# A change to a kernel

A Trainium2 kernel in Tile for eight cores. Each change is traced through the code before it is run; then its result is given, and at the end why.

## The inputs

From the reference program:

~~~python
kernel_name = 'mk_seq_postln_d1_jaxref_r4_49c945'
_drawn_inputs = setup_float32
def setup_float32(seed: int=0):
    np.random.seed(seed)
    _w = jnp.asarray
    def _L0_attn_setup():
        import jax, jax.numpy as jnp
        import numpy as np
        DIM_MODEL = 512
        DQK = 64
        DV = 64
        NUM_HEADS = 32
        NUM_GROUPS = 8
        H_PER_G = NUM_HEADS // NUM_GROUPS
        ROPE_THETA = 10000.0
        RMS_EPS = 1e-06
        def _rope(x):
            d = x.shape[-1]
            s = x.shape[-2]
            inv_freq = 1.0 / ROPE_THETA ** (jnp.arange(0, d, 2, dtype=jnp.float32) / d)
            ang = jnp.arange(s, dtype=jnp.float32)[:, None] * inv_freq[None, :]
            cos, sin = (jnp.cos(ang), jnp.sin(ang))
            x1, x2 = (x[..., :d // 2], x[..., d // 2:])
            return jnp.concatenate([x1 * cos - x2 * sin, x2 * cos + x1 * sin], axis=-1)
        key = jax.random.key(0)
        k1, k2, k3 = jax.random.split(key, 3)
        b, s = (2, 512)
        concat = NUM_HEADS * DQK + NUM_GROUPS * (DQK + DV)
        x = jax.random.normal(k1, (b, s, DIM_MODEL), dtype=jnp.float32)
        w_in = jax.random.normal(k2, (concat, DIM_MODEL), dtype=jnp.float32) * DIM_MODEL ** (-0.5)
        w_out = jax.random.normal(k3, (DIM_MODEL, NUM_HEADS * DV), dtype=jnp.float32) * (NUM_HEADS * DV) ** (-0.5)
        rms_w = jnp.ones((DIM_MODEL,), dtype=jnp.float32)
        return {'x': x, 'w_in': w_in, 'w_out': w_out, 'rms_w': rms_w}
    _L0_attn_in = _L0_attn_setup()
    def _L0_ffn_setup():
        import jax, jax.numpy as jnp
        import numpy as np
        def ternary_quantize(t, threshold, scale):
            return jnp.where(t > threshold, scale, jnp.where(t < -threshold, -scale, 0.0)).astype(t.dtype)
        key = jax.random.key(0)
        k1, k2, k3 = jax.random.split(key, 3)
        B, S, D = (4, 1024, 512)
        x = jax.random.normal(k1, (B, S, D), dtype=jnp.float32)
        weight = jax.random.normal(k2, (D, D), dtype=jnp.float32) * 0.02
        rram_variation = jax.random.normal(k3, (D, D), dtype=jnp.float32) * 0.05
        return {'x': x, 'weight': weight, 'rram_variation': rram_variation}
    _L0_ffn_in = _L0_ffn_setup()
    _d = {'L0_attn_x': _L0_attn_in['x'], 'L0_attn_w_in': _L0_attn_in['w_in'], 'L0_attn_w_out': _L0_attn_in['w_out'], 'L0_attn_rms_w': _L0_attn_in['rms_w'], 'L0_ffn_weight': _L0_ffn_in['weight'], 'L0_ffn_rram_variation': _L0_ffn_in['rram_variation']}
    _x0 = _d['L0_attn_x']
    _d['L0_attn_x'] = jax.random.normal(jax.random.fold_in(jax.random.key(0), 1), (2, 1024, 512), dtype=_x0.dtype)
    del _x0
    return _d
def setup_float32(seed=0):
    import zlib
    import numpy as np
    out = dict(_drawn_inputs(seed))
    spreads = {'L0_attn_rms_w': (1.0, 0.2)}
    factors = {}
    for name, (base, spread) in spreads.items():
        noise = np.random.default_rng([zlib.crc32(name.encode()), seed]).standard_normal(out[name].shape)
        drawn = base * np.exp(spread * noise) if base else spread * noise
        out[name] = jnp.asarray(drawn.astype(out[name].dtype))
    for name, factor in factors.items():
        out[name] = (out[name] * factor).astype(out[name].dtype)
    return out
def setup_inputs():
    return {k: jnp.asarray(v).astype(jnp.bfloat16) for k, v in setup_float32(0).items()}
~~~

## The kernel

This version passes the check below.

~~~python
import numpy as np
import ml_dtypes
from concourse import mybir, bass
from concourse.libnrt import (PhysicalAddress, get_dma_mask_from_physical, logical_to_physical_core_id)
ET = mybir.EngineType
AF = mybir.ActivationFunctionType
OP = mybir.AluOpType
BF = mybir.dt.bfloat16
F32 = mybir.dt.float32
bf16 = ml_dtypes.bfloat16
def input_shard_spec():
    return {
        "L0_attn_x": ("core_a", None, None),
        "L0_attn_w_out": (None, ("core_b", "hbm")),
    }
def _peer(arm, r):
    lg = arm.logical - arm.logical % 8 + r
    ph = logical_to_physical_core_id(lg, arm.node_id_4, trn_type="TRN2")
    pa = PhysicalAddress.from_phys(ph, node_id=arm.node_id_4)
    return pa, get_dma_mask_from_physical(int(arm) % 128, ph)
def _pick(mask, lo, n):
    e = [k for k in range(16) if mask >> k & 1]
    return sum(1 << k for k in e[lo:lo + n])
def _tables():
    d, s = 64, 1024
    inv = 1.0 / 10000.0 ** (np.arange(0, d, 2, dtype=np.float32) / d)
    ang = np.arange(s, dtype=np.float32)[:, None] * inv[None, :].astype(np.float32)
    cos, sin = np.cos(ang).T, np.sin(ang).T
    c = np.concatenate([cos] * 4, 0)
    sn = np.concatenate([-sin, sin, -sin, sin], 0)
    ident = np.eye(128, dtype=np.float32)
    rot = np.zeros((128, 128), np.float32)
    for m in range(128):
        rot[m ^ 32, m] = 1.0
    pair = 0.5 * (np.arange(128)[:, None] % 64 == np.arange(128)[None, :] % 64)
    return c.astype(bf16), sn.astype(bf16), np.concatenate([ident, rot, 2 * ident], 1).astype(bf16), pair.astype(np.float32)
def kernel(tc, ins, outs):
    nc = tc.nc
    x, w_in, w_out = ins["L0_attn_x"], ins["L0_attn_w_in"], ins["L0_attn_w_out"]
    rms_w, fw, fv = ins["L0_attn_rms_w"], ins["L0_ffn_weight"], ins["L0_ffn_rram_variation"]
    out = outs[0]
    tcos, tsin, tmat, tpair = _tables()
    dcos = nc.inline_tensor(tcos, name="tcos")
    dsin = nc.inline_tensor(tsin, name="tsin")
    dmat = nc.inline_tensor(tmat, name="tmat")
    dpair = nc.inline_tensor(tpair, name="tpair")
    def mm(o, l, r, start, stop):
        nc.tensor.matmul(o, lhsT=l, rhs=r, start=start, stop=stop, skip_group_check=True)
    with (
        tc.tile_pool(name="const", bufs=1) as cp,
        tc.tile_pool(name="work", bufs=2) as wp,
        tc.tile_pool(name="psS", bufs=2, space=bass.MemoryType.PSUM) as psS,
        tc.tile_pool(name="psO", bufs=2, space=bass.MemoryType.PSUM) as psO,
        tc.tile_pool(name="psM", bufs=2, space=bass.MemoryType.PSUM) as psM,
        tc.manual_schedule(),
    ):
        xT = cp.tile([128, 4, 1024], BF, name="xT")
        wraw = cp.tile([128, 4, 768], BF, name="wraw")
        rw = cp.tile([128, 4], BF, name="rw")
        mats = cp.tile([128, 384], BF, name="mats")
        ident, rotm, ident2 = mats[:, 0:128], mats[:, 128:256], mats[:, 256:384]
        cosT = cp.tile([128, 1024], BF, name="cosT")
        sinT = cp.tile([128, 1024], BF, name="sinT")
        nc.sync.dma_start_transpose(out=xT[:, :, 0:256], in_=x[0, 0:256, :])
        sq4 = nc.sync.partition_id() % 4
        nc.sync.dma_start_transpose(out=wraw[:, :, 512:640], in_=w_in[bass.ds(sq4 * 128 + 2048, 128), :])
        nc.sync.dma_start_transpose(out=wraw[:, :, 0:512], in_=w_in[bass.ds(sq4 * 512, 512), :])
        nc.sync.dma_start_transpose(out=wraw[:, :, 640:768], in_=w_in[bass.ds(sq4 * 128 + 2560, 128), :])
        nc.scalar.dma_start(out=rw[:], in_=rms_w[:].rearrange("(k p) -> p k", p=128))
        nc.scalar.dma_start(out=cosT[:, 0:256], in_=dcos[:, 0:256])
        nc.scalar.dma_start(out=sinT[:, 0:256], in_=dsin[:, 0:256])
        nc.scalar.dma_start(out=mats[:], in_=dmat[:, :])
        nc.scalar.preload_act_table_set("natural_log_exp_and_others")
        for b in range(1, 4):
            nc.sync.dma_start_transpose(out=xT[:, :, b * 256:(b + 1) * 256], in_=x[0, b * 256:(b + 1) * 256, :])
        nc.sync.dma_start(out=cosT[:, 256:1024], in_=dcos[:, 256:1024])
        nc.sync.dma_start(out=sinT[:, 256:1024], in_=dsin[:, 256:1024])
        woT = cp.tile([128, 4, 512], BF, name="woT")
        fT = cp.tile([128, 4, 512], BF, name="fT")
        vT = cp.tile([128, 4, 512], BF, name="vT")
        nc.sync.dma_start_transpose(out=woT[:], in_=w_out[:, :])
        nc.sync.dma_start_transpose(out=fT[:], in_=fw[:, :])
        nc.sync.dma_start_transpose(out=vT[:], in_=fv[:, :])
        pair = cp.tile([128, 128], F32, name="pair")
        nc.sync.dma_start(out=pair[:], in_=dpair[:, :])
        xres = [cp.tile([128, 512 if e == 0 else 256], BF, name=f"xres{e}") for e in range(3)]
        nc.sync.dma_start(out=xres[0][:], in_=x[0, bass.ds(sq4 * 128, 128), :])
        for e in (1, 2):
            for o in range(2):
                nc.sync.dma_start(out=xres[e][64 * o:64 * o + 64, :],
                                  in_=x[0, bass.ds(sq4 * 64 + 256 + 256 * e, 64), o * 256:(o + 1) * 256])
        eps5 = cp.tile([128, 1], F32, name="eps5")
        eps6 = cp.tile([128, 1], F32, name="eps6")
        nc.vector.memset(eps5[:], 1e-5)
        nc.vector.memset(eps6[:], 1e-6)
        ln33 = cp.tile([128, 1], F32, name="ln33")
        nc.vector.memset(ln33[:], float(np.log(0.33)))
        ones = cp.tile([128, 128], BF, name="ones")
        nc.vector.memset(ones[:], 1.0)
        v1 = cp.tile([128, 8, 2, 65], BF, name="v1")
        nc.vector.memset(v1[:, :, :, 64:65], 1.0)
        rcv = [cp.tile([128, 4, 512 if e == 0 else 256], BF, name=f"rcv{e}") for e in range(3)]
        g = [cp.tile([128, 8 if e == 0 else 4, 512], BF, name=f"g{e}") for e in range(3)]
        for e in range(3):
            nc.gpsimd.memset(g[e][:], 0.0)
        wT = cp.tile([128, 4, 768], BF, name="wT")
        qk = cp.tile([128, 5, 1024], BF, name="qk")
        ob = cp.tile([128, 8, 512], BF, name="ob")
        oT = cp.tile([128, 4, 1024], BF, name="oT")
        wfT = cp.tile([128, 4, 512], BF, name="wfT")
        def scale_w(part):
            for k in range(4):
                if part == "q":
                    o = wT[:, k, 0:512].rearrange("p (h g d) -> p g h d", h=4, g=2)
                    i = wraw[:, k, 0:512].rearrange("p (g h d) -> p g h d", h=4, g=2)
                else:
                    c = 512 if part == "k" else 640
                    o, i = wT[:, k, c:c + 128], wraw[:, k, c:c + 128]
                nc.vector.tensor_scalar(out=o, in0=i, scalar1=rw[:, k:k + 1], scalar2=None, op0=OP.mult)
        rb, cs, s4s, qss = {}, {}, {}, {}
        def prep0(b):
            bs = slice(b * 256, (b + 1) * 256)
            sq = wp.tile([128, 4, 256], BF, name="sq")
            nc.scalar.activation(out=sq[:], in_=xT[:, :, bs], func=AF.Square)
            s2 = wp.tile([128, 2, 256], BF, name="s2")
            nc.vector.tensor_tensor(out=s2[:], in0=sq[:, 0:2, :], in1=sq[:, 2:4, :], op=OP.add)
            s4 = wp.tile([128, 256], BF, name="s4")
            nc.vector.tensor_tensor(out=s4[:], in0=s2[:, 0, :], in1=s2[:, 1, :], op=OP.add)
            s4s[b] = s4
        def prep1(b):
            bs = slice(b * 256, (b + 1) * 256)
            s4 = s4s.pop(b)
            ps = psM.tile([128, 258], F32, name="pss", tag="M")
            mm(ps[:, 0:256], ones[:], s4[:], True, True)
            for j in range(2):
                mm(ps[:, 256 + j:257 + j], s4[:, j * 128:(j + 1) * 128], ones[:, 0:1], True, True)
            lr = wp.tile([128, 258], F32, name="lr")
            nc.scalar.activation(out=lr[:], in_=ps[:], func=AF.Ln, scale=1.0 / 512, bias=eps6[:])
            r = wp.tile([128, 258], F32, name="rb")
            nc.scalar.activation(out=r[:], in_=lr[:], func=AF.Exp, scale=-0.5)
            c = wp.tile([128, 2, 256], BF, name="cs")
            nc.vector.tensor_tensor(out=c[:, 0, :], in0=cosT[:, bs], in1=r[:, 0:256], op=OP.mult)
            nc.vector.tensor_tensor(out=c[:, 1, :], in0=sinT[:, bs], in1=r[:, 0:256], op=OP.mult)
            rb[b], cs[b] = r, c
        def feats(f):
            return slice(512, 640) if f == 0 else slice((f - 1) * 128, f * 128)
        def proj(b, f0, n):
            bs = slice(b * 256, (b + 1) * 256)
            ps = psM.tile([128, 512], F32, name="ps", tag="M")
            for j in range(n):
                for k in range(4):
                    mm(ps[:, j * 256:(j + 1) * 256], wT[:, k, feats(f0 + j)], xT[:, k, bs], k == 0, k == 3)
            if n == 1:
                for j in range(2):
                    for k in range(4):
                        mm(ps[:, 256 + j * 128:384 + j * 128], xT[:, k, b * 256 + j * 128:b * 256 + (j + 1) * 128],
                           wT[:, k, 640:768], k == 0, k == 3)
            m = n * 256
            qs = wp.tile([128, 512], BF, name="qs", bufs=3)
            nc.scalar.copy(out=qs[:, 0:m], in_=ps[:, 0:m])
            if n == 1:
                for j in range(2):
                    nc.vector.tensor_scalar(out=v1[:, 2 * b + j, :, 0:64],
                                            in0=ps[:, 256 + j * 128:384 + j * 128].rearrange("p (g d) -> p g d", g=2),
                                            scalar1=rb[b][:, 256 + j:257 + j], scalar2=None, op0=OP.mult)
            qss[b, f0] = qs
        def rope(b, f0, n):
            bs = slice(b * 256, (b + 1) * 256)
            m = n * 256
            qs = qss.pop((b, f0))
            pr = psM.tile([128, 512], F32, name="pr", tag="M")
            mm(pr[:, 0:m], rotm, qs[:, 0:m], True, True)
            c = cs[b]
            cb = c[:, 0, :].unsqueeze(1).to_broadcast([128, n, 256])
            sb = c[:, 1, :].unsqueeze(1).to_broadcast([128, n, 256])
            t1 = wp.tile([128, 2, 256], BF, name="t1")
            nc.vector.tensor_tensor(out=t1[:, 0:n], in0=qs[:, 0:m].rearrange("p (j t) -> p j t", j=n), in1=cb, op=OP.mult)
            t2 = wp.tile([128, 2, 256], BF, name="t2")
            nc.vector.tensor_tensor(out=t2[:, 0:n], in0=pr[:, 0:m].rearrange("p (j t) -> p j t", j=n), in1=sb, op=OP.mult)
            nc.vector.tensor_tensor(out=qk[:, f0:f0 + n, bs], in0=t1[:, 0:n], in1=t2[:, 0:n], op=OP.add)
        def block(b):
            return [lambda: proj(b, 0, 2), lambda: proj(b, 2, 2), lambda: rope(b, 0, 2), lambda: proj(b, 4, 1),
                    lambda: rope(b, 2, 2), lambda: rope(b, 4, 1)]
        def ffn_weights(a):
            t = wp.tile([128, 512], BF, name="ft")
            nc.vector.tensor_scalar(out=t[:], in0=fT[:, a, :], scalar1=0.2, scalar2=None, op0=OP.is_gt)
            u = wp.tile([128, 512], BF, name="fu")
            nc.vector.scalar_tensor_tensor(out=u[:], in0=fT[:, a, :], scalar=-0.2, in1=t[:], op0=OP.is_lt, op1=OP.subtract)
            t3 = wp.tile([128, 512], BF, name="ft3")
            nc.vector.tensor_scalar(out=t3[:], in0=vT[:, a, :], scalar1=-0.5, scalar2=None, op0=OP.mult)
            nc.vector.scalar_tensor_tensor(out=wfT[:, a, :], in0=u[:], scalar=0.3, in1=t3[:], op0=OP.mult, op1=OP.add)
        its = [(c, h, i) for c in range(4) for h in range(4) for i in range(c + 1)]
        P, po = {}, {}
        def qk_it(n):
            c, h, i = its[n]
            diag = i == 0
            pair = c if diag else i - 1
            s = psS.tile([128, 2, 512], F32, name="s", tag="S")
            for sub in range(2):
                kb = 2 * pair + sub
                q0 = 128 if diag and sub else 0
                for gg in range(2):
                    sl = slice(64 * gg, 64 * gg + 64)
                    mm(s[:, gg, sub * 256:sub * 256 + 256 - q0], qk[sl, 0, kb * 128:(kb + 1) * 128],
                       qk[sl, 1 + h, c * 256 + q0:(c + 1) * 256], True, True)
            m = 384 if diag else 512
            p = wp.tile([128, 2, 512], BF, name="p", bufs=5)
            nc.scalar.activation(out=p[:, :, 0:m], in_=s[:, :, 0:m], func=AF.Exp, scale=0.125)
            if diag:
                pd = p[:].rearrange("p g (s q) -> p g s q", s=2)[:, :, :, 0:128]
                nc.gpsimd.affine_select(out=pd, in_=pd, pattern=[[0, 2], [0, 2], [1, 128]], base=0,
                                        channel_multiplier=-1, compare_op=OP.is_ge, fill=0.0)
            P[n] = p
        def pv_it(n):
            c, h, i = its[n]
            diag = i == 0
            pair = c if diag else i - 1
            if diag:
                po[c, h] = psO.tile([128, 2, 2, 65], F32, name="po")
            p = P.pop(n)
            first = diag
            for sub in range(2):
                for gg in range(2):
                    for qb in range(2):
                        if diag and sub and not qb:
                            continue
                        col = sub * 256 + (0 if diag and sub else qb * 128)
                        mm(po[c, h][:, gg, qb, :], p[:, gg, col:col + 128], v1[:, 2 * pair + sub, gg, :], first, i == c)
                        first = False
            if i == c:
                o = po.pop((c, h))
                rl = wp.tile([128, 2, 2, 1], F32, name="rl")
                nc.vector.reciprocal(out=rl[:], in_=o[:, :, :, 64:65])
                nc.vector.tensor_tensor(
                    out=ob[:, 2 * c:2 * c + 2, :].rearrange("p q (g h d) -> p g q h d", g=2, h=4)[:, :, :, h, :],
                    in0=o[:, :, :, 0:64], in1=rl[:].to_broadcast([128, 2, 2, 64]), op=OP.mult)
        def turn(c, hp, pool=psM, tag="M"):
            pt = pool.tile([128, 2, 256], BF, name="pt", tag=tag)
            for gg in range(2):
                for qb in range(2):
                    o = gg * 256 + hp * 128
                    nc.tensor.transpose(pt[:, gg, qb * 128:(qb + 1) * 128], ob[:, 2 * c + qb, o:o + 128], ident)
            nc.vector.tensor_copy(out=oT[:].rearrange("p (g hp) t -> p hp g t", g=2)[:, hp, :, c * 256:(c + 1) * 256], in_=pt[:])
        def stats(z, halves):
            st = wp.tile([128, 6], F32, name="st")
            nc.vector.bn_stats(out=st[:], in_=z)
            mv = wp.tile([128, 2], F32, name="mv")
            nc.vector.bn_aggr(out=mv[:], in_=st[:])
            lv = wp.tile([128, 1], F32, name="lv")
            if not halves:
                nc.scalar.activation(out=lv[:], in_=mv[:, 1:2], func=AF.Ln, bias=eps5[:])
                return mv[:, 0:1], lv
            nc.vector.scalar_tensor_tensor(out=mv[:, 1:2], in0=mv[:, 0:1], scalar=mv[:, 0:1], in1=mv[:, 1:2],
                                           op0=OP.mult, op1=OP.add)
            pm = psO.tile([128, 2], F32, name="pm", tag="po")
            mm(pm[:], pair[:], mv[:], True, True)
            m2 = wp.tile([128, 2], F32, name="m2")
            nc.vector.tensor_copy(out=m2[:], in_=pm[:])
            nv = wp.tile([128, 1], F32, name="nv")
            nc.vector.scalar_tensor_tensor(out=nv[:], in0=m2[:, 0:1], scalar=m2[:, 0:1], in1=m2[:, 1:2],
                                           op0=OP.mult, op1=OP.subtract)
            nc.scalar.activation(out=lv[:], in_=nv[:], func=AF.Ln, scale=-1.0, bias=eps5[:])
            return m2[:, 0:1], lv
        with tc.tile_pool(name="keep", bufs=1) as kp:
          go = {}
          its_done = set()
          def run(tokens):
            for t in tokens.split():
                f, arg = t[0], t[1:]
                if f == "q":
                    qk_it(int(arg))
                elif f == "p":
                    pv_it(int(arg))
                elif f in "ABC":
                    proj(int(arg), 2 * "ABC".index(f), 2 if f != "C" else 1)
                elif f in "abc":
                    rope(int(arg), 2 * "abc".index(f), 2 if f != "c" else 1)
                elif f == "s":
                    prep0(int(arg))
                elif f == "S":
                    prep1(int(arg))
                elif f == "w":
                    scale_w(arg)
                elif f == "f":
                    ffn_weights(int(arg))
                elif f == "T":
                    turn(int(arg[0]), int(arg[1]))
                else:
                    go[t]()
          run("s0 wk S0 wq A0 wv s1 B0 a0 C0 b0 q0 c0 S1 A1 q1 s2 B1 q2 a1 C1 q3 p0 p1 b1 S2 p2 p3 c1")
          run("q4 q5 A2 q6 p4 p5 B2 s3 q7 p6 a2 q8 p7 C2 S3 q9 p8 b2 q10 p9 A3 q11 p10 c2 p11 B3 ")
          with tc.collective(replica_groups=[list(range(8))],
                             shared_outs=[t[:] for t in rcv + g], sems=6) as cc:
            snd = {}
            def part0(e, t, ks=(0, 2, 1, 3)):
                t0 = (0, 512, 768)[e] + t * 128
                if (e, t) not in go:
                    go[e, t] = psM.tile([128, 512], F32, name="pw", tag="M")
                ps = go[e, t]
                for k in ks:
                    mm(ps[:], oT[:, k, t0:t0 + 128], woT[:, k, :], k == 0, k == 3)
            def part1(e, t, eng):
                if e not in snd:
                    snd[e] = kp.tile([128, 4 if e == 0 else 2, 512], BF, name=f"snd{e}")
                ps = go.pop((e, t))
                (nc.scalar.copy if eng == "a" else nc.vector.tensor_copy)(out=snd[e][:, t, :], in_=ps[:])
            def send(e):
                for arm in tc.SwitchCoreId([ET.Pool]):
                    me = arm.logical % 8
                    tr = []
                    def put(s, d, pa, mask):
                        tr.append(bass.RemoteDMATransfer(
                            srcs=[bass.Src(s)], dsts=[bass.Dst(d, rid=pa.rid, pnc=pa.pnc, write_sem=cc.sems[e].sem)],
                            dma_engine_mask=mask))
                    for i in range(4):
                        pa, m = _peer(arm, me - me % 4 + i)
                        if e == 0:
                            put(snd[e][:, i, :], rcv[e][:, me % 4, :], pa, _pick(m, 4 * i, 4))
                        else:
                            for o in range(2):
                                put(snd[e][64 * (i % 2):64 * (i % 2) + 64, i // 2, o * 256:(o + 1) * 256],
                                    rcv[e][64 * o:64 * o + 64, me % 4, :], pa, _pick(m, 4 * i + 2 * o, 2))
                    cc.remote_dma_fused(tr)
                cc.wait_inc(cc.sems[e], 16, acquire=[rcv[e][:]], expected_ns=3500)
            def tail(e):
                halves = e > 0
                w = 256 if halves else 512
                z = psM.tile([128, 512], F32, name="z", tag="M")[:, 0:w]
                mm(z, ident2, xres[e][:], True, False)
                for i in range(4):
                    mm(z, ident, rcv[e][:, i, :], False, i == 3)
                mean, lv = stats(z, halves)
                yield
                th = wp.tile([128, 1], F32, name="th")
                nc.scalar.activation(out=th[:], in_=lv[:], func=AF.Exp, scale=0.5, bias=ln33[:])
                rs = wp.tile([128, 1], F32, name="rs")
                nc.scalar.activation(out=rs[:], in_=lv[:], func=AF.Exp, scale=-0.5)
                lo = wp.tile([128, 1], F32, name="lo")
                nc.vector.tensor_tensor(out=lo[:], in0=mean, in1=th[:], op=OP.subtract)
                a = wp.tile([128, 512], BF, name="a")[:, 0:w]
                nc.vector.tensor_scalar(out=a, in0=z, scalar1=mean, scalar2=th[:], op0=OP.subtract, op1=OP.is_gt)
                nq = wp.tile([128, 512], BF, name="nq")[:, 0:w]
                nc.vector.scalar_tensor_tensor(out=nq, in0=z, scalar=lo[:], in1=a, op0=OP.is_lt, op1=OP.subtract)
                x1 = wp.tile([128, 512], F32, name="x1")[:, 0:w]
                nc.vector.tensor_scalar(out=x1, in0=z, scalar1=mean, scalar2=rs[:], op0=OP.subtract, op1=OP.mult)
                yield
                pt = psM.tile([128, 4, 128], BF, name="pt2", tag="M")
                for k in range(w // 128):
                    nc.tensor.transpose(pt[:, k, :], nq[:, k * 128:(k + 1) * 128], ident)
                nqT = wp.tile([128, 4, 128], BF, name="nqT")
                nc.vector.tensor_copy(out=nqT[:, 0:w // 128, :], in_=pt[:, 0:w // 128, :])
                yield
                hp = psM.tile([128, 512], F32, name="hp", tag="M")[:, 0:w]
                for k in range(4):
                    if halves:
                        for o in range(2):
                            mm(hp[64 * o:64 * o + 64], nqT[:, k % 2, 64 * (k // 2):64 * (k // 2) + 64],
                               wfT[:, k, o * 256:(o + 1) * 256], k == 0, k == 3)
                    else:
                        mm(hp, nqT[:, k, :], wfT[:, k, :], k == 0, k == 3)
                z2 = wp.tile([128, 512], F32, name="z2")[:, 0:w]
                nc.vector.tensor_tensor(out=z2, in0=hp, in1=x1, op=OP.add)
                yield
                mean, lv = stats(z2, halves)
                yield
                rs = wp.tile([128, 1], F32, name="rs2")
                nc.scalar.activation(out=rs[:], in_=lv[:], func=AF.Exp, scale=-0.5)
                o_ = kp.tile([128, w], BF, name=f"o{e}")
                nc.vector.tensor_scalar(out=o_[:], in0=z2, scalar1=mean, scalar2=rs[:], op0=OP.subtract, op1=OP.mult)
                yield
                for arm in tc.SwitchCoreId([ET.Pool]):
                    me = arm.logical % 8
                    pa, m = _peer(arm, 0)
                    q = me % 4
                    tr = []
                    for o in range(2):
                        if halves:
                            s = o_[64 * o:64 * o + 64, :]
                            d = g[e][64 * (q % 2):64 * (q % 2) + 64, 2 * (me // 4) + q // 2, o * 256:(o + 1) * 256]
                        else:
                            s, d = o_[:, o * 256:(o + 1) * 256], g[e][:, me, o * 256:(o + 1) * 256]
                        tr.append(bass.RemoteDMATransfer(
                            srcs=[bass.Src(s)], dsts=[bass.Dst(d, rid=pa.rid, pnc=pa.pnc, write_sem=cc.sems[3 + e].sem)],
                            dma_engine_mask=_pick(m, 4 * o, 4)))
                    cc.remote_dma_fused(tr)
                    if me == 0:
                        cc.wait_inc(cc.sems[3 + e], 64, acquire=[g[e][:]], expected_ns=3500)
                r0, n = ((0, 4), (512, 2), (768, 2))[e]
                for b in range(2):
                    nc.sync.dma_start(out=out[b, r0:r0 + n * 128, :].rearrange("(j p) m -> p j m", p=128),
                                      in_=g[e][:, n * b:n * b + n, :])
            for e in range(3):
                it = tail(e)
                for j in range(8):
                    go[f"t{e}{j}"] = lambda it=it: next(it, None)
                go[f"X{e}"] = lambda e=e: send(e)
                for t in range(4):
                    go[f"m{e}{t}"] = lambda e=e, t=t: part0(e, t)
                    go[f"e{e}{t}a"] = lambda e=e, t=t: part1(e, t, "a")
                    go[f"e{e}{t}v"] = lambda e=e, t=t: part1(e, t, "v")
            go["g2"] = lambda: [part0(2, t, (0, 2)) for t in range(2)]
            go["G2"] = lambda: [part0(2, t, (1, 3)) for t in range(2)]
            go["U3"] = lambda: turn(3, 1, psS, "S")
            run("q12 q13 a3 C3 q14 p12 p13 b3 q15 p14 T00 q16 p15 c3 q17 p16 T01 f0 q18 p17 T10 q19 p18 T11 f1 "
                "q20 p19 m00 q21 p20 e00a m01 f2 q22 p21 e01v m02 q23 p22 e02a m03 p23 e03v f3 X0")
            run("q24 q25 T20 q26 p24 p25 T21 q27 p26 m10 q28 p27 e10v m11 q29 p28 e11a X1 t00 q30 p29 t01 q31 p30 p31 t02 q32 "
                "t03 q33 p32 t04 t10 q34 p33 t05 t11 q35 p34 t06 p35 T30 q36 t12 t07 q37 p36 t13 q38 p37 t14 q39 p38 t15 t16 g2 p39 t17 "
                "U3 G2 e20a e21v X2 t20 t21 t22 t23 t24 t25 t26 t27")
~~~

## The check

Each version is built for the chip and then run in the instruction-level simulator with its race detector on. The run must end, and the outputs must be finite and agree with the reference within bounds. A version can fail by a data race, a semaphore race, a deadlock, NaN or inf, wrong values, a read of memory that it has not written, or a refusal by the build. The simulator fills memory that was never written with NaN and refuses most reads of bytes that still belong to an earlier tile. Tile gives a tile its slot at its first write; tiles of one tag take their slots in the order in which the code first writes them, while other ready work may be reordered; a deadlock over slots is found when the kernel is built.

## Change 1, to the kernel above

~~~diff
--- before.py
+++ after.py
@@ -97,6 +97,8 @@
         nc.vector.memset(ln33[:], float(np.log(0.33)))
         ones = cp.tile([128, 128], BF, name="ones")
         nc.vector.memset(ones[:], 1.0)
+        zeros = cp.tile([128, 512], BF, name="zeros")
+        nc.vector.memset(zeros[:], 0.0)
         v1 = cp.tile([128, 8, 2, 65], BF, name="v1")
         nc.vector.memset(v1[:, :, :, 64:65], 1.0)
         rcv = [cp.tile([128, 4, 512 if e == 0 else 256], BF, name=f"rcv{e}") for e in range(3)]
@@ -117,7 +119,7 @@
                     c = 512 if part == "k" else 640
                     o, i = wT[:, k, c:c + 128], wraw[:, k, c:c + 128]
                 nc.vector.tensor_scalar(out=o, in0=i, scalar1=rw[:, k:k + 1], scalar2=None, op0=OP.mult)
-        rb, cs, s4s, qss = {}, {}, {}, {}
+        rb, cs, s4s, qss, qrs = {}, {}, {}, {}, {}
         def prep0(b):
             bs = slice(b * 256, (b + 1) * 256)
             sq = wp.tile([128, 4, 256], BF, name="sq")
@@ -136,9 +138,9 @@
                 mm(ps[:, 256 + j:257 + j], s4[:, j * 128:(j + 1) * 128], ones[:, 0:1], True, True)
             lr = wp.tile([128, 258], F32, name="lr")
             nc.scalar.activation(out=lr[:], in_=ps[:], func=AF.Ln, scale=1.0 / 512, bias=eps6[:])
-            r = wp.tile([128, 258], F32, name="rb")
+            r = cp.tile([128, 258], F32, name=f"rb{b}")
             nc.scalar.activation(out=r[:], in_=lr[:], func=AF.Exp, scale=-0.5)
-            c = wp.tile([128, 2, 256], BF, name="cs")
+            c = cp.tile([128, 2, 256], BF, name=f"cs{b}")
             nc.vector.tensor_tensor(out=c[:, 0, :], in0=cosT[:, bs], in1=r[:, 0:256], op=OP.mult)
             nc.vector.tensor_tensor(out=c[:, 1, :], in0=sinT[:, bs], in1=r[:, 0:256], op=OP.mult)
             rb[b], cs[b] = r, c
@@ -155,32 +157,35 @@
                     for k in range(4):
                         mm(ps[:, 256 + j * 128:384 + j * 128], xT[:, k, b * 256 + j * 128:b * 256 + (j + 1) * 128],
                            wT[:, k, 640:768], k == 0, k == 3)
-            m = n * 256
-            qs = wp.tile([128, 512], BF, name="qs", bufs=3)
-            nc.scalar.copy(out=qs[:, 0:m], in_=ps[:, 0:m])
+            if b not in qss:
+                qss[b] = cp.tile([128, 5, 256], BF, name=f"qs{b}")
+            nc.scalar.copy(out=qss[b][:, f0:f0 + n, :], in_=ps[:, 0:n * 256].rearrange("p (j t) -> p j t", j=n))
             if n == 1:
                 for j in range(2):
                     nc.vector.tensor_scalar(out=v1[:, 2 * b + j, :, 0:64],
                                             in0=ps[:, 256 + j * 128:384 + j * 128].rearrange("p (g d) -> p g d", g=2),
                                             scalar1=rb[b][:, 256 + j:257 + j], scalar2=None, op0=OP.mult)
-            qss[b, f0] = qs
+        def rotate(b):
+            qrs[b] = cp.tile([128, 5, 256], BF, name=f"qr{b}")
+            for i in range(4):
+                nc.sync.dma_start(out=qrs[b][32 * i:32 * i + 32], in_=qss[b][32 * (i ^ 1):32 * (i ^ 1) + 32])
         def rope(b, f0, n):
             bs = slice(b * 256, (b + 1) * 256)
-            m = n * 256
-            qs = qss.pop((b, f0))
-            pr = psM.tile([128, 512], F32, name="pr", tag="M")
-            mm(pr[:, 0:m], rotm, qs[:, 0:m], True, True)
+            qs = qss[b][:, f0:f0 + n, :]
+            if b in qrs:
+                pr = qrs[b][:, f0:f0 + n, :]
+            else:
+                pt = psM.tile([128, 512], F32, name="pr", tag="M")
+                mm(pt[:, 0:n * 256], rotm, qs.rearrange("p j t -> p (j t)"), True, True)
+                pr = pt[:, 0:n * 256].rearrange("p (j t) -> p j t", j=n)
             c = cs[b]
             cb = c[:, 0, :].unsqueeze(1).to_broadcast([128, n, 256])
             sb = c[:, 1, :].unsqueeze(1).to_broadcast([128, n, 256])
-            t1 = wp.tile([128, 2, 256], BF, name="t1")
-            nc.vector.tensor_tensor(out=t1[:, 0:n], in0=qs[:, 0:m].rearrange("p (j t) -> p j t", j=n), in1=cb, op=OP.mult)
-            t2 = wp.tile([128, 2, 256], BF, name="t2")
-            nc.vector.tensor_tensor(out=t2[:, 0:n], in0=pr[:, 0:m].rearrange("p (j t) -> p j t", j=n), in1=sb, op=OP.mult)
+            t1 = wp.tile([128, 5, 256], BF, name="t1")
+            nc.vector.tensor_tensor(out=t1[:, 0:n], in0=qs, in1=cb, op=OP.mult)
+            t2 = wp.tile([128, 5, 256], BF, name="t2")
+            nc.vector.tensor_tensor(out=t2[:, 0:n], in0=pr, in1=sb, op=OP.mult)
             nc.vector.tensor_tensor(out=qk[:, f0:f0 + n, bs], in0=t1[:, 0:n], in1=t2[:, 0:n], op=OP.add)
-        def block(b):
-            return [lambda: proj(b, 0, 2), lambda: proj(b, 2, 2), lambda: rope(b, 0, 2), lambda: proj(b, 4, 1),
-                    lambda: rope(b, 2, 2), lambda: rope(b, 4, 1)]
         def ffn_weights(a):
             t = wp.tile([128, 512], BF, name="ft")
             nc.vector.tensor_scalar(out=t[:], in0=fT[:, a, :], scalar1=0.2, scalar2=None, op0=OP.is_gt)
@@ -241,26 +246,30 @@
                     o = gg * 256 + hp * 128
                     nc.tensor.transpose(pt[:, gg, qb * 128:(qb + 1) * 128], ob[:, 2 * c + qb, o:o + 128], ident)
             nc.vector.tensor_copy(out=oT[:].rearrange("p (g hp) t -> p hp g t", g=2)[:, hp, :, c * 256:(c + 1) * 256], in_=pt[:])
-        def stats(z, halves):
+        def stats(z, halves, res):
             st = wp.tile([128, 6], F32, name="st")
             nc.vector.bn_stats(out=st[:], in_=z)
             mv = wp.tile([128, 2], F32, name="mv")
             nc.vector.bn_aggr(out=mv[:], in_=st[:])
             lv = wp.tile([128, 1], F32, name="lv")
             if not halves:
+                yield
                 nc.scalar.activation(out=lv[:], in_=mv[:, 1:2], func=AF.Ln, bias=eps5[:])
-                return mv[:, 0:1], lv
+                res.extend([mv[:, 0:1], lv])
+                return
             nc.vector.scalar_tensor_tensor(out=mv[:, 1:2], in0=mv[:, 0:1], scalar=mv[:, 0:1], in1=mv[:, 1:2],
                                            op0=OP.mult, op1=OP.add)
-            pm = psO.tile([128, 2], F32, name="pm", tag="po")
+            yield
+            pm = psM.tile([128, 2], F32, name="pm", tag="M")
             mm(pm[:], pair[:], mv[:], True, True)
             m2 = wp.tile([128, 2], F32, name="m2")
             nc.vector.tensor_copy(out=m2[:], in_=pm[:])
             nv = wp.tile([128, 1], F32, name="nv")
             nc.vector.scalar_tensor_tensor(out=nv[:], in0=m2[:, 0:1], scalar=m2[:, 0:1], in1=m2[:, 1:2],
                                            op0=OP.mult, op1=OP.subtract)
+            yield
             nc.scalar.activation(out=lv[:], in_=nv[:], func=AF.Ln, scale=-1.0, bias=eps5[:])
-            return m2[:, 0:1], lv
+            res.extend([m2[:, 0:1], lv])
         with tc.tile_pool(name="keep", bufs=1) as kp:
           go = {}
           its_done = set()
@@ -275,6 +284,14 @@
                     proj(int(arg), 2 * "ABC".index(f), 2 if f != "C" else 1)
                 elif f in "abc":
                     rope(int(arg), 2 * "abc".index(f), 2 if f != "c" else 1)
+                elif f == "R":
+                    rotate(int(arg))
+                elif f == "r":
+                    rope(int(arg), 0, 5)
+                elif f == "W":
+                    pw = psM.tile([128, 512], F32, name="pw", tag="M")
+                    for _ in range(int(arg)):
+                        mm(pw[:], ones[:], zeros[:], True, True)
                 elif f == "s":
                     prep0(int(arg))
                 elif f == "S":
@@ -287,8 +304,8 @@
                     turn(int(arg[0]), int(arg[1]))
                 else:
                     go[t]()
-          run("s0 wk S0 wq A0 wv s1 B0 a0 C0 b0 q0 c0 S1 A1 q1 s2 B1 q2 a1 C1 q3 p0 p1 b1 S2 p2 p3 c1")
-          run("q4 q5 A2 q6 p4 p5 B2 s3 q7 p6 a2 q8 p7 C2 S3 q9 p8 b2 q10 p9 A3 q11 p10 c2 p11 B3 ")
+          run("W12 s0 wk S0 wq A0 wv B0 s1 a0 C0 b0 s2 c0 S1 A1 B1 s3 q0 C1 R1 q1 S2 A2 q2 q3 p0 p1 B2 r1 C2 R2 p2 p3 S3")
+          run("q4 q5 A3 q6 q7 p4 p5 B3 r2 q8 q9 p6 p7 C3 R3 q10 q11 p8 p9 T00 T01 q12 q13 p10 p11 r3")
           with tc.collective(replica_groups=[list(range(8))],
                              shared_outs=[t[:] for t in rcv + g], sems=6) as cc:
             snd = {}
@@ -329,12 +346,19 @@
                 mm(z, ident2, xres[e][:], True, False)
                 for i in range(4):
                     mm(z, ident, rcv[e][:, i, :], False, i == 3)
-                mean, lv = stats(z, halves)
-                yield
+                if e < 2:
+                    zs = wp.tile([128, 512], F32, name="zs")[:, 0:w]
+                    nc.scalar.copy(out=zs, in_=z)
+                    z = zs
+                yield
+                res = []
+                yield from stats(z, halves, res)
+                mean, lv = res
                 th = wp.tile([128, 1], F32, name="th")
                 nc.scalar.activation(out=th[:], in_=lv[:], func=AF.Exp, scale=0.5, bias=ln33[:])
                 rs = wp.tile([128, 1], F32, name="rs")
                 nc.scalar.activation(out=rs[:], in_=lv[:], func=AF.Exp, scale=-0.5)
+                yield
                 lo = wp.tile([128, 1], F32, name="lo")
                 nc.vector.tensor_tensor(out=lo[:], in0=mean, in1=th[:], op=OP.subtract)
                 a = wp.tile([128, 512], BF, name="a")[:, 0:w]
@@ -360,11 +384,12 @@
                         mm(hp, nqT[:, k, :], wfT[:, k, :], k == 0, k == 3)
                 z2 = wp.tile([128, 512], F32, name="z2")[:, 0:w]
                 nc.vector.tensor_tensor(out=z2, in0=hp, in1=x1, op=OP.add)
-                yield
-                mean, lv = stats(z2, halves)
-                yield
+                res = []
+                yield from stats(z2, halves, res)
+                mean, lv = res
                 rs = wp.tile([128, 1], F32, name="rs2")
                 nc.scalar.activation(out=rs[:], in_=lv[:], func=AF.Exp, scale=-0.5)
+                yield
                 o_ = kp.tile([128, w], BF, name=f"o{e}")
                 nc.vector.tensor_scalar(out=o_[:], in0=z2, scalar1=mean, scalar2=rs[:], op0=OP.subtract, op1=OP.mult)
                 yield
@@ -391,8 +416,7 @@
                                       in_=g[e][:, n * b:n * b + n, :])
             for e in range(3):
                 it = tail(e)
-                for j in range(8):
-                    go[f"t{e}{j}"] = lambda it=it: next(it, None)
+                go[f"t{e}"] = lambda it=it: next(it, None)
                 go[f"X{e}"] = lambda e=e: send(e)
                 for t in range(4):
                     go[f"m{e}{t}"] = lambda e=e, t=t: part0(e, t)
@@ -401,8 +425,7 @@
             go["g2"] = lambda: [part0(2, t, (0, 2)) for t in range(2)]
             go["G2"] = lambda: [part0(2, t, (1, 3)) for t in range(2)]
             go["U3"] = lambda: turn(3, 1, psS, "S")
-            run("q12 q13 a3 C3 q14 p12 p13 b3 q15 p14 T00 q16 p15 c3 q17 p16 T01 f0 q18 p17 T10 q19 p18 T11 f1 "
-                "q20 p19 m00 q21 p20 e00a m01 f2 q22 p21 e01v m02 q23 p22 e02a m03 p23 e03v f3 X0")
-            run("q24 q25 T20 q26 p24 p25 T21 q27 p26 m10 q28 p27 e10v m11 q29 p28 e11a X1 t00 q30 p29 t01 q31 p30 p31 t02 q32 "
-                "t03 q33 p32 t04 t10 q34 p33 t05 t11 q35 p34 t06 p35 T30 q36 t12 t07 q37 p36 t13 q38 p37 t14 q39 p38 t15 t16 g2 p39 t17 "
-                "U3 G2 e20a e21v X2 t20 t21 t22 t23 t24 t25 t26 t27")
+            run("q14 q15 p12 p13 T10 T11 f0 q16 q17 p14 p15 m00 e00a f1 q18 q19 p16 p17 m01 e01v f2 q20 q21 p18 p19 m02 e02a f3 "
+                "q22 q23 p20 p21 m03 e03v X0 q24 q25 p22 p23 T20 T21")
+            run("q26 q27 p24 p25 m10 e10a m11 e11v X1 q28 q29 p26 p27 t0 t0 q30 q31 p28 p29 t0 t0 q32 q33 t1 p30 p31 t0 t0 t1 q34 q35 t1 p32 p33 t0 t0 t1 t0 "
+                "q36 q37 t0 t1 p34 p35 t0 t1 t0 T30 q38 q39 t0 t1 p36 p37 t1 t1 t1 p38 t1 p39 t1 g2 t1 t1 t1 t1 U3 t1 t1 t1 G2 e20a e21v X2 " + "t0 t1 " * 6 + "t2 " * 20)
~~~

### Trace

1. The hunks in order.
 - `zeros`: new [128,512] BF tile in `cp`, memset by DVE.
 - `qrs` dict added.
 - `rb{b}` and `cs{b}` move from `wp` (two slots) to `cp`, one tile per block.
 - `proj` copies into `qss[b]`, a [128,5,256] tile; `rotate` adds four sync DMAs into `qr{b}`; `rope` takes `qrs` or the PE path; `t1`/`t2` grow to five planes; `block` goes.
 - `stats` becomes a generator; `pm` moves from psO tag "po" to psM tag "M".
 - Tokens `R`, `r`, `W` are added and the first two schedules change.
 - `tail`: `zs` copy for e<2, yields moved.
 - `t{e}` closures replace `t{e}{j}`; the last schedules are rewritten.

2. Warm-up. `mm(pw[:], ones[:], zeros[:], True, True)` runs twelve times: 128x128 stationary, 512 fp32 columns, exactly one bank. Both operands are written by `nc.vector.memset` before `run`. Nothing reads `pw`, so its slot frees after the twelfth matmul. Tag "M" has two slots, and `S0` can take either.

3. Is each `cp` tile separate, or do `rb0..rb3` share one buffer? `xres{e}` are made in one comprehension in the same bufs=1 pool and are all live together, so the explicit name distinguishes them. Thus `cs1` survives `S2`, which comes before `r1`.

4. Rotation. The matrix has `rot[m ^ 32, m] = 1.0`, so pr[m] = qs[m^32]. The DMA for i=0 puts partitions 32-63 into 0-31; i=1 puts 0-31 into 32-63; i=2 and i=3 swap 64-95 and 96-127. All 128 partitions are written, with five planes each. The PE permutation of bf16 values was exact, so the numbers agree. Partitions are moved through dim 0 only, as the Trainium skill's SBUF page requires, and dtypes match, so HWDGE does no cast.

5. Is every plane of `qss[b]` written before `R`? `A` writes 0:2, `B` 2:4, `C` 4:5. `R1` follows A1, B1, C1; `R2` follows A2, B2, C2; `R3` follows A3, B3, C3. Tile tracks the copy-to-DMA and DMA-to-DVE edges. The sync queue holds only input loads ahead of these DMAs, and none of the loads waits on `qk`, so there is no cycle.

6. `rope(b,0,5)`: qs, pr, cb and sb are all [128,5,256]; both SBUF inputs start at partition 0, so the two-quadrant hazard is absent. `qk[:, 0:5, bs]` is fully written. Block 0 has no `qrs` entry: a0 and b0 use 512 columns, c0 uses 256, all within one bank.

7. Are `qk` and `v1` ready for attention? Iterations 0-3 are c=0, 4-11 c=1, 12-23 c=2, 24-39 c=3. q0 follows c0; q4 follows r1; q12 follows r2; q24 follows r3. `v1` for blocks 1, 2, 3 comes from C1, C2, C3, before p4, p12, p24. Each C follows its S, so `rb[b]` exists.

8. Work slots. `s4`: s1 and s2 are live until S1, then s3 follows S1, so at most two. `p` has five slots: q0-q3 gives four live; p4 p5 precede q8 q9; every later pair of q also peaks at four (for instance 36-39 after p35). The order closes this.

9. Output order. T00/T01 need iterations 0-3 and follow p9. T10/T11 need up to 11 and follow p13. T20/T21 need up to 23 and follow p23. T30 needs heads 0 and 1 of c=3, ending at 31, and follows p35. U3 follows p39. m00 follows T11 and m10 follows T21. g2 reads k=0,2, written by T30; G2 reads k=1,3, written by U3. All four e0 copies precede X0, both e1 copies X1, both e2 copies X2.

10. The tight place is tag "M". `g2` opens two `pw` tiles, filling both slots until e20a and e21v. A step of tail 1 allocating "M" between them would wait for ever. How many steps has tail(1)? (1) z and zs, (2) bn to the first yield, (3) pm, (4) Ln/th/rs, (5) lo/a/nq/x1, (6) pt2, (7) hp, z2 and the second bn, (8) pm, (9) Ln/rs2, (10) o_, (11) send. That is 11.

11. Counting `t1` before `g2`: one after q33, one before q34, one after q35, one before the line's last t0: 4. Then after q36 q37: 5; after p35: 6; after q39: 7; three after p37: 10; after p38: 11; after p39: 12. All 11 are spent before `g2`, and later calls are no-ops through `next(it, None)`. For tail 0 the segments number 9 (no pm), and the ninth `t0` is the one just before q36. The suspected slot deadlock does not arise.

12. Other "M" tiles across yields: for e<2 `z = zs` frees z in its own segment, and pm, pt2 and hp are each consumed where they are made. For e=2, z stays in one slot through segment 5 and pm takes the other; pt2 comes only after x1. The `t2` calls start after e20a/e21v. Two slots suffice. Twenty `t2` calls cover 11.

13. Interleaved tails in `wp`: each keeps at most one live tile per tag: the first `mv` dies at x1 (t0 #4), the second comes at t0 #6, and tail 1's first at t1 #2. Two slots hold them, even in strict rotation: tail 1's second `mv` (t1 #7) follows t0 #9. `zs` has one per tail. Tail 2 starts when both are finished.

14. Generators: both branches of `stats` yield and then extend `res` by two items, so `mean, lv = res` unpacks. `pair` there is the outer constant tile. bn_stats and the later DVE operations read `zs` in SBUF fp32, which is legal. No yield lies inside a `SwitchCoreId` arm.

15. Collective order on Pool: X0, X1, tail 0's send, tail 1's send, X2, tail 2's send. Core 0 waits for 64 on `sems[3]` and `sems[4]` before X2, while every other core issues those sends before its own X2 wait. No circular wait across cores. Counts and semaphore owners are unaltered.

16. Space: growth is about 28 KiB, and the constants came to roughly 96 KiB before it, well within 208 KiB. PSUM stays at 4+2+2 banks.

17. Weighing: no fault was found. The riskiest change is the pair of "M" slots held from `g2` to `e21v`; the twelve `t1` calls before `g2`, against 11 segments, close it. The riskiest new read is `qrs[b]`, closed by four DMAs covering all partitions after A, B and C. The forecast is a pass.

Verdict before the run: it passes the check (chance of passing: 88 in 100).

### Result

The version passed the check.

## Why change 1 passed

A near version deadlocked:

~~~text
concourse.bass_interp.DeadlockException: Deadlock detected!
Tile hp_2214 (needed by I-2215, InstMatmult from kernel.py::48) is waiting for a slot of tag 'M' of pool 'psM' (bufs=2); all of that tag's slots are held by pm_2197, z_2145.
If the tiles on a line above must be live at the same time, raise bufs= for their tag or give some of them another tag.
Core 0, ins I-2216, InstMatmult from kernel.py::48 deadlocked waiting for instruction I-2215, InstMatmult from kernel.py::48 to start in instruction I-2216
Core 0, ins I-2217, InstMatmult from kernel.py::48 deadlocked waiting for instruction I-2216, InstMatmult from kernel.py::48 to start in instruction I-2217
[cut]
~~~

From that version to this one:

~~~diff
--- before.py
+++ after.py
@@ -263,5 +263,4 @@
             pm = psM.tile([128, 2], F32, name="pm", tag="M")
             mm(pm[:], pair[:], mv[:], True, True)
-            yield
             m2 = wp.tile([128, 2], F32, name="m2")
             nc.vector.tensor_copy(out=m2[:], in_=pm[:])
@@ -348,4 +347,8 @@
                 for i in range(4):
                     mm(z, ident, rcv[e][:, i, :], False, i == 3)
+                if e < 2:
+                    zs = wp.tile([128, 512], F32, name="zs")[:, 0:w]
+                    nc.scalar.copy(out=zs, in_=z)
+                    z = zs
                 yield
                 res = []
@@ -369,5 +372,4 @@
                 for k in range(w // 128):
                     nc.tensor.transpose(pt[:, k, :], nq[:, k * 128:(k + 1) * 128], ident)
-                yield
                 nqT = wp.tile([128, 4, 128], BF, name="nqT")
                 nc.vector.tensor_copy(out=nqT[:, 0:w // 128, :], in_=pt[:, 0:w // 128, :])
@@ -381,5 +383,4 @@
                     else:
                         mm(hp, nqT[:, k, :], wfT[:, k, :], k == 0, k == 3)
-                yield
                 z2 = wp.tile([128, 512], F32, name="z2")[:, 0:w]
                 nc.vector.tensor_tensor(out=z2, in0=hp, in1=x1, op=OP.add)
~~~

The tightest place is tag "M" of `psM`, with two slots, while tails 0 and 1 alternate. In this version every "M" tile of those tails is written and last read within one token. `zs = wp.tile(...)` with `nc.scalar.copy(out=zs, in_=z)` frees `z` at once, and `m2` is copied from `pm` with no `yield` between. So `hp`, in tail 0's sixth `t0`, finds free slots.

The near version lacked these. Counting its yields under the same schedule, tail 1's third `t1` wrote `pm` and stopped, with `z` still needed up to `x1`. The next `t0` was tail 0's seventh, since the extra `yield` before `nqT` shifts the count, and it wrote `hp`. The message names exactly this: `hp_2214` waits, and `pm_2197, z_2145` hold both slots. The tail numbers come from the count; the message does not print them. The copy that would release `pm` stood in the next `t1`, after `hp` in the code's order and after `z2`, the `nc.vector` operation of the eighth `t0` that reads `hp`.

The rule, from the kernel's `tc.manual_schedule()` and the message: each engine keeps its code order, so a slot whose releasing work comes behind the waiting write in the code, and on its engine behind an operation that needs that write, may never be freed, as here. `g2` is the other tight place; tail 1's 11 steps are spent by the 12 `t1` calls before it.

On a chip. No chip run of this version is shown, and a pass in the simulator leaves that open.

The trace in hindsight. The forecast was right. Step 12 decided it: `z = zs`, and `pm`, `pt2` and `hp` consumed where made. Step 17 ranked the `g2` slots above it, but steps 10 and 11 close those, with correct counts.

False: step 5, "only input loads ahead": the four DMAs of `R1` stand ahead of `R2`'s, and eight ahead of `R3`'s. False: step 15, "Core 0 waits for 64" before X2: `cc.wait_inc`, as it is called here, executes nothing and holds no engine; core 0's later accesses of `g[e]` wait. Its "X2 wait" is the same kind of call, so it holds no engine either; later accesses of `rcv[2]` wait. Step 16, "about 28 KiB": the changed tiles add 30,224 bytes, about 29.5 KiB per partition; its 96 KiB base counts only the const pool and omits the work and keep pools.

The pass settles the simulated slot and space doubts.

To carry over. When interleaved generators share a small PSUM tag, replay the token order and list the tiles live at each yield: a tile held across a yield can block another generator's first write if its releasing read comes later in the code.
